# A change to a kernel

A Trainium2 kernel in Tile for eight cores. Each change is traced through the code before it is run; then its result is given, and at the end why.

## The inputs

From the reference program:

~~~python
kernel_name = 'mk_prb_d1_jaxref_r8_4fb7e9'
~~~

The reference program's inputs, by name, type and shape, before any split over the cores:

~~~text
L0_attn_x: bfloat16 [1, 2048, 128]
L0_attn_w_qkv: bfloat16 [3072, 128]
L0_attn_w_fproj: bfloat16 [64, 32]
L0_attn_b_fproj: bfloat16 [64]
L0_attn_w_out: bfloat16 [128, 1024]
L0_attn_b_out: bfloat16 [128]
L0_ffn_w_router: bfloat16 [8, 128]
L0_ffn_w_gate: bfloat16 [256, 128]
L0_ffn_w_down: bfloat16 [8, 128, 256]
~~~

## The kernel

This version passes the check below.

~~~python
import numpy as np
import ml_dtypes
from concourse import mybir
import concourse.bass as bass
from concourse.libnrt import PhysicalAddress
from concourse.replica_groups import get_dma_mask_from_physical, logical_to_physical_core_id
F = mybir.ActivationFunctionType
A = mybir.AluOpType
AX = mybir.AxisListType
BF = mybir.dt.bfloat16
F32 = mybir.dt.float32
N = 2048
D = 128
NT = 16
HD = 64
NE = 8
CAP = 320
EPS = 1e-5
def input_shard_spec():
    return {}
def _tables():
    bf = ml_dtypes.bfloat16
    pos = (np.arange(128)[None, :] * NT + np.arange(NT)[:, None]).reshape(-1).astype(np.float32)
    freqs = (10000.0 ** (-np.arange(0, HD, 2, dtype=np.float32) / HD)).astype(np.float32)
    ang = (pos[None, :] * freqs[:, None]).astype(np.float64)
    cos = np.repeat(np.cos(ang), 2, axis=0)
    sin = np.repeat(np.sin(ang), 2, axis=0)
    cs = np.stack([np.tile(cos, (2, 1)), np.tile(sin, (2, 1))], axis=1)
    ff = np.arange(1, 17, dtype=np.float64)
    fa = pos[None, :].astype(np.float64) * ff[:, None]
    four = np.concatenate([np.sin(fa), np.cos(fa), np.ones((1, N))], axis=0)
    ident = np.eye(128)
    tri = np.triu(np.ones((128, 128)), 1)
    return cs.astype(bf), four.astype(bf), np.concatenate([ident, tri], axis=1).astype(bf)
def _peers(arm):
    first = arm.logical - arm.logical % 8
    phys = [logical_to_physical_core_id(first + r, arm.node_id_4) for r in range(8)]
    return arm.logical % 8, arm.pa.phys, phys
def kernel(tc, ins, outs):
    nc = tc.nc
    x = ins["L0_attn_x"]
    wqkv = ins["L0_attn_w_qkv"]
    wf = ins["L0_attn_w_fproj"]
    bfp = ins["L0_attn_b_fproj"]
    wout = ins["L0_attn_w_out"]
    bout = ins["L0_attn_b_out"]
    wr = ins["L0_ffn_w_router"]
    wg = ins["L0_ffn_w_gate"]
    wd = ins["L0_ffn_w_down"]
    out = outs[0]
    cs_np, four_np, cm_np = _tables()
    cs_d = nc.inline_tensor(cs_np, name="rope_cs")
    four_d = nc.inline_tensor(four_np, name="fourier")
    cm_d = nc.inline_tensor(cm_np, name="cmats")
    PE, ACT = mybir.EngineType.PE, mybir.EngineType.Activation
    DVE, POOL = mybir.EngineType.DVE, mybir.EngineType.Pool
    with (
        tc.sbuf_pool(name="const", bufs=1) as cp,
        tc.sbuf_pool(name="work", bufs=2) as wk,
        tc.psum_pool(name="ps", bufs=2) as ps,
    ):
        nc.scalar.preload_act_table_set("natural_log_exp_and_others")
        log = []
        S = [ps.tile([128, 2, 512], F32, tag=f"s{k}", bufs=1, name=f"s{k}") for k in range(3)]
        O = ps.tile([128, 2, 512], F32, tag="o", bufs=1, name="o")
        turn = [0]
        def slot(dt=F32):
            t = S[turn[0] % 3]
            turn[0] += 1
            return t if dt == F32 else t[:].bitcast(dt)
        xt = cp.tile([128, 9, D], BF, name="xt")
        xb = cp.tile([128, 2, D], BF, name="xb")
        xv = x[0, :, :].rearrange("(p i) d -> p i d", i=NT)
        cm = cp.tile([128, 256], BF, name="cm")
        ident = cm[:, 0:128]
        tri = cm[:, 128:256]
        wqk = cp.tile([128, 3, D], BF, name="wqk")
        cs = cp.tile([128, 2, N], BF, name="cs")
        four = cp.tile([33, N], BF, name="four")
        wfs = cp.tile([64, 32], BF, name="wfs")
        wft = cp.tile([33, 128], BF, name="wft")
        wos = cp.tile([128, 8, D], BF, name="wos")
        wgs = cp.tile([128, 2, D], BF, name="wgs")
        wrs = cp.tile([8, D], BF, name="wrs")
        wds = cp.tile([128, NE, 256], BF, name="wds")
        bo = cp.tile([128, D], BF, name="bo")
        def ldx(c):
            nc.sync.dma_start(out=xt[:, 4 * c : 4 * c + 4, :], in_=xv[:, 4 * c : 4 * c + 4, :])
        def ldcs(c, q=nc.sync):
            q.dma_start(out=cs[:, :, 512 * c : 512 * c + 512], in_=cs_d[:, :, 512 * c : 512 * c + 512])
        ldx(0)
        apid = nc.scalar.partition_id()
        nc.scalar.dma_start(
            out=wqk[:],
            in_=wqkv[:, :].rearrange("(j o) d -> o j d", j=3)[bass.ds(apid * 128, 128), :, :],
        )
        nc.scalar.dma_start(out=xt[:, 8, :], in_=xv[:, bass.ds(apid + 8, 1), :].rearrange("p i d -> p (i d)"))
        ldx(1)
        nc.sync.dma_start(out=cm[:], in_=cm_d[:, :])
        ldcs(0)
        nc.sync.dma_start(out=wfs[:], in_=wf[:, :])
        nc.sync.dma_start(
            out=wft[32:33, :].rearrange("o (r d) -> o r d", r=2),
            in_=bfp[:].unsqueeze(0).unsqueeze(0).to_broadcast([1, 2, 64]),
        )
        nc.sync.dma_start(out=four[:], in_=four_d[:, :])
        ldcs(1)
        ldcs(2)
        ldcs(3)
        nc.sync.dma_start(out=wrs[:], in_=wr[:, :])
        nc.sync.dma_start(out=wgs[:], in_=wg[:, :].rearrange("(a o) d -> o a d", o=128))
        nc.sync.dma_start(out=wds[:], in_=wd[:, :, :].rearrange("e d h -> d e h"))
        spid = nc.sync.partition_id()
        nc.sync.dma_start(out=xb[:], in_=xv[:, bass.ds(spid * 2, 2), :])
        nc.sync.dma_start(out=bo[:], in_=bout[:].unsqueeze(0).to_broadcast([128, D]))
        nc.sync.dma_start(out=wos[:], in_=wout[:, :].rearrange("o (r d) -> o r d", d=128))
        vpid = nc.vector.partition_id()
        epsb = cp.tile([128, 1], F32, name="epsb")
        vaug = cp.tile([128, NT, 2, 65], BF, name="vaug")
        wT = cp.tile([128, 5, 128], BF, name="wT")
        st = cp.tile([128, 9, 6], F32, name="st")
        mv = cp.tile([128, 9, 2], F32, name="mv")
        rstd = cp.tile([128, 9], F32, name="rstd")
        xn = cp.tile([128, 9, D], BF, name="xn")
        xnT = cp.tile([128, N], BF, name="xnT")
        fenc = cp.tile([128, N], BF, name="fenc")
        qT = cp.tile([128, N], BF, name="qT")
        kT = cp.tile([128, N], BF, name="kT")
        recvA = cp.tile([128, 8, 256], BF, name="recvA")
        recvB = cp.tile([128, 8, 512], BF, name="recvB")
        resall = cp.tile([128, 8, 2, D], BF, name="resall")
        res = cp.tile([128, 2, D], BF, name="res")
        base = cp.tile([128, 2, D], F32, name="base")
        woT = cp.tile([128, 8, D], BF, name="woT")
        lgE = cp.tile([128, NT, NE], F32, name="lgE")
        comb = cp.tile([128, NT, NE], F32, name="comb")
        wrT = cp.tile([128, NE], BF, name="wrT")
        wgT = cp.tile([128, 256], BF, name="wgT")
        wdT = cp.tile([128, 2, NE, D], BF, name="wdT")
        nc.vector.memset(epsb[:], EPS)
        nc.gpsimd.memset(vaug[:, :, :, 64:65], 1.0)
        warm = cp.tile([128, 512], BF, name="warm")
        nc.vector.memset(warm[:], 0.0)
        nc.gpsimd.memset(resall[:].rearrange("p r j d -> p (r j d)").bitcast(F32), 0.0)
        nc.gpsimd.memset(recvA[:].rearrange("p r c -> p (r c)").bitcast(F32), 0.0)
        nc.gpsimd.memset(recvB[:].rearrange("p r c -> p (r c)").bitcast(F32), 0.0)
        def stats(c):
            for i in range(4 * c, 4 * c + 4):
                nc.vector.bn_stats(st[:, i, :], xt[:, i, :])
            for i in range(4 * c, 4 * c + 4):
                nc.vector.bn_aggr(mv[:, i, :], st[:, i, :])
        def rs(i0, i1):
            sl = slice(i0, i1)
            lv = wk.tile([128, i1 - i0], F32, name=f"lv{i1 - i0}")
            nc.scalar.activation(lv[:], mv[:, sl, 1], F.Ln, bias=epsb[:])
            nc.scalar.activation(rstd[:, sl], lv[:], F.Exp, scale=-0.5)
        def norm(i, eng):
            eng.tensor_scalar(
                xn[:, i, :], xt[:, i, :], mv[:, i, 0:1], rstd[:, i : i + 1], op0=A.subtract, op1=A.mult
            )
        def xtr_mm(dst, c):
            for j in range(4):
                nc.tensor.transpose(dst[:, 128 * j : 128 * j + 128], xn[:, 4 * c + j, :], ident)
        def fe_mm(dst, c):
            nc.tensor.matmul(dst, wft[:], four[:, 512 * c : 512 * c + 512], start=True, stop=True)
        def proj(ps_ap, j, sl):
            nc.tensor.matmul(ps_ap, wT[:, j, :], xnT[:, sl], start=True, stop=True)
        def rope_u(c, j, dst):
            sl = slice(512 * c, 512 * c + 512)
            pa = slot()
            proj(pa[:, 0, :], j, sl)
            proj(pa[:, 1, :], 3 + j, sl)
            t1 = wk.tile([128, 512], BF, name="t1")
            nc.vector.tensor_tensor(out=t1[:], in0=pa[:, 0, :], in1=cs[:, 0, sl], op=A.mult)
            t2 = wk.tile([128, 512], BF, name="t2")
            nc.vector.tensor_tensor(out=t2[:], in0=pa[:, 1, :], in1=cs[:, 1, sl], op=A.mult)
            t3 = wk.tile([128, 512], BF, name="t3")
            nc.vector.tensor_tensor(out=t3[:], in0=t1[:], in1=fenc[:, sl], op=A.add)
            nc.vector.tensor_tensor(out=dst[:, sl], in0=t3[:], in1=t2[:], op=A.add)
        def v_mm(dst, c):
            for j in range(4):
                i = 4 * c + j
                nc.tensor.matmul(
                    dst[:, 128 * j : 128 * j + 128], xnT[:, 128 * i : 128 * i + 128], wT[:, 2, :], start=True, stop=True
                )
        def v_out(src, c, copy):
            copy(vaug[:, 4 * c : 4 * c + 4, :, 0:64], src.rearrange("p (i h d) -> p i h d", i=4, h=2))
        def vproj(*cs_):
            pv = slot()
            for k, c in enumerate(cs_):
                v_mm(pv[:, k, :], c)
            for k, c in enumerate(cs_):
                v_out(pv[:, k, :], c, nc.vector.tensor_copy)
        BLOCKS = [(0, 4), (4, 4), (8, 4), (12, 2), (14, 1), (15, 1)]
        with (
            tc.collective(
                replica_groups=[list(range(8))], shared_outs=[recvA[:], recvB[:], resall[:], xnT[:, 1024:2048]], sems=6
            ) as cc,
            tc.manual_schedule(engines={PE, ACT, DVE, POOL}),
        ):
            sem_a, sem_r, sem_b, sem_x = cc.sems[0], cc.sems[1], cc.sems[2:5], cc.sems[5]
            def warmup(dst, n):
                for _ in range(n):
                    nc.tensor.matmul(dst, warm[:, 0:128], warm[:], start=True, stop=True)
            def bn(i):
                nc.vector.bn_stats(st[:, i, :], xt[:, i, :])
            def ag(i):
                nc.vector.bn_aggr(mv[:, i, :], st[:, i, :])
            def tt(out, in0, in1, op):
                nc.vector.tensor_tensor(out=out, in0=in0, in1=in1, op=op)
            warmup(O[:, 0, :], 8)
            for i in range(4):
                bn(i)
            for i in range(4):
                ag(i)
            rs(0, 4)
            for i in range(4, 7):
                bn(i)
            tw = slot(BF)[:, 0, :]
            x1 = slot(BF)
            tx, tf = x1[:, 0, :], x1[:, 1, :]
            for j in range(3):
                nc.tensor.transpose(tw[:, 128 * j : 128 * j + 128], wqk[:, j, :], ident)
            nc.tensor.transpose(tf[0:32, 0:64], wfs[:], ident[0:64, 0:64])
            warmup(O[:, 0, :], 1)
            for i in range(4):
                norm(i, nc.vector)
            nc.scalar.copy(wT[:, 0:3, :], tw[:, 0:384].rearrange("p (j d) -> p j d", j=3))
            src = tw[:, 0:256].rearrange("p (g i two) -> p g i two", g=4, two=2)
            dst = wT[:, 3:5, :].rearrange("p j (h two i) -> p (j h) two i", h=2, two=2)
            nc.scalar.mul(dst[:, :, 0, :], src[:, :, :, 1], -1.0)
            nc.scalar.copy(dst[:, :, 1, :], src[:, :, :, 0])
            xtr_mm(tx, 0)
            bn(7)
            bn(8)
            nc.vector.tensor_copy(xnT[:, 0:512], tx[:, 0:512])
            for i in range(4, 9):
                ag(i)
            for r in range(2):
                nc.vector.tensor_copy(wft[0:32, 64 * r : 64 * r + 64], tf[0:32, 0:64])
            rs(4, 9)
            pb = slot()
            pa = slot()
            proj(pa[:, 0, :], 0, slice(0, 512))
            proj(pb[:, 0, :], 3, slice(0, 512))
            proj(pa[:, 1, :], 1, slice(0, 512))
            proj(pb[:, 1, :], 4, slice(0, 512))
            fe_mm(O[:, 0, :], 0)
            v_mm(O[:, 1, :], 0)
            x1 = slot()
            warmup(x1[:, 1, :], 4)
            qb = wk.tile([128, 512], BF, name="qb", bufs=1)
            kb = wk.tile([128, 512], BF, name="kb", bufs=1)
            nc.scalar.copy(qb[:], pb[:, 0, :])
            nc.scalar.copy(kb[:], pb[:, 1, :])
            nc.scalar.copy(fenc[:, 0:512], O[:, 0, :])
            v_out(O[:, 1, :], 0, nc.scalar.copy)
            for i in range(6, 9):
                norm(i, nc.gpsimd)
            c1, c2, c3 = (cp.tile([128, 512], BF, name=f"c{k}") for k in range(3))
            d1, d2, d3 = (cp.tile([128, 512], BF, name=f"d{k}") for k in range(3))
            ka, kz = slice(0, 128), slice(128, 512)
            tt(c1[:], pa[:, 0, :], cs[:, 0, 0:512], A.mult)
            tt(d1[:, ka], pa[:, 1, ka], cs[:, 0, ka], A.mult)
            for i in range(4, 6):
                norm(i, nc.vector)
            tt(c2[:], qb[:], cs[:, 1, 0:512], A.mult)
            tt(d2[:, ka], kb[:, ka], cs[:, 1, ka], A.mult)
            tt(c3[:], c1[:], c2[:], A.add)
            tt(d3[:, ka], d1[:, ka], d2[:, ka], A.add)
            tt(qT[:, 0:512], c3[:], fenc[:, 0:512], A.add)
            tt(kT[:, ka], d3[:, ka], fenc[:, ka], A.add)
            tt(d1[:, kz], pa[:, 1, kz], cs[:, 0, kz], A.mult)
            tx = x1[:].bitcast(BF)[:, 0, :]
            xtr_mm(tx, 1)
            nc.vector.tensor_copy(xnT[:, 512:1024], tx[:, 0:512])
            tt(d2[:, kz], kb[:, kz], cs[:, 1, kz], A.mult)
            tt(d3[:, kz], d1[:, kz], d2[:, kz], A.add)
            tt(kT[:, kz], d3[:, kz], fenc[:, kz], A.add)
            def qk(b, t):
                i0, n = BLOCKS[b]
                k = 4 // n
                s = slot()
                for j in range(k):
                    for h in range(2):
                        kt = k * t + j
                        nc.tensor.matmul(
                            s[:, h, 128 * n * j : 128 * n * (j + 1)],
                            kT[64 * h : 64 * h + 64, 128 * kt : 128 * kt + 128],
                            qT[64 * h : 64 * h + 64, 128 * i0 : 128 * (i0 + n)],
                            start=True,
                            stop=True,
                        )
                p = wk.tile([128, 2, 512], BF, name="p", bufs=14)
                nc.scalar.activation(p[:], s[:], F.Exp, scale=0.125)
                return p
            def av(o, b, p, t):
                i0, n = BLOCKS[b]
                k = 4 // n
                for j in range(k):
                    kt = k * t + j
                    for h in range(2):
                        for u in range(n):
                            c = (j * n + u) * 128
                            nc.tensor.matmul(
                                o[:, h, 65 * u : 65 * u + 65],
                                p[:, h, c : c + 128],
                                vaug[:, kt, h, :],
                                start=(kt == 0 and u == 0),
                                stop=(kt == NT - 1),
                                skip_group_check=True,
                            )
            def finish_dve(b, o):
                i0, n = BLOCKS[b]
                rec = wk.tile([128, 2, n], F32, name=f"rec{n}")
                on = wk.tile([128, n, 2, 64], BF, name=f"on{n}")
                ov = o[:, :, 0 : 65 * n].rearrange("p h (u e) -> p h u e", e=65)
                nc.vector.reciprocal(rec[:], ov[:, :, :, 64])
                nc.vector.tensor_tensor(
                    out=on[:].rearrange("p u h d -> p h u d"),
                    in0=ov[:, :, :, 0:64],
                    in1=rec[:].unsqueeze(3).to_broadcast([128, 2, n, 64]),
                    op=A.mult,
                )
                return on
            def finish_pe(b, on):
                i0, n = BLOCKS[b]
                to = slot(BF)[:, 0, :]
                for u in range(n):
                    nc.tensor.transpose(
                        to[:, 128 * u : 128 * u + 128], on[:, u, :, :].rearrange("p h d -> p (h d)"), ident
                    )
                if b < 3:
                    oT = wk.tile([128, 512], BF, name="oT")
                    dst = oT[:]
                else:
                    c0 = 128 * (i0 - 12)
                    dst = recvB[:, 0, c0 : c0 + 128 * n]
                nc.vector.tensor_copy(dst, to[:, 0 : 128 * n])
                for arm in tc.SwitchCoreId([POOL]):
                    me, here, phys = _peers(arm)
                    if b < 3:
                        for half in range(2):
                            to_r = 2 * b + half
                            if to_r == me:
                                nc.gpsimd.tensor_copy(recvA[:, me, :], oT[:, 256 * half : 256 * half + 256])
                                inc = sum(
                                    get_dma_mask_from_physical(phys[r], here).bit_count() for r in range(8) if r != me
                                )
                                cc.wait_inc(sem_a, inc, acquire=[recvA[:]])
                            else:
                                pa = PhysicalAddress.from_phys(phys[to_r], node_id=arm.node_id_4)
                                cc.remote_dma(
                                    recvA[:, me, :],
                                    oT[:, 256 * half : 256 * half + 256],
                                    remote_sem=sem_a,
                                    pid=pa.pnc,
                                    routing_id=pa.rid,
                                    dma_engine_mask=get_dma_mask_from_physical(here, phys[to_r]),
                                )
                    elif me == 0:
                        inc = sum(get_dma_mask_from_physical(phys[r], here).bit_count() for r in range(1, 8))
                        cc.wait_inc(sem_b[b - 3], inc, acquire=[recvB[:, :, c0 : c0 + 128 * n]])
                    else:
                        pa = PhysicalAddress.from_phys(phys[0], node_id=arm.node_id_4)
                        cc.remote_dma(
                            recvB[:, me, c0 : c0 + 128 * n],
                            dst,
                            remote_sem=sem_b[b - 3],
                            pid=pa.pnc,
                            routing_id=pa.rid,
                            dma_engine_mask=get_dma_mask_from_physical(here, phys[0]),
                        )
            ov_out = out[0, :, :].rearrange("(p i) d -> p i d", i=NT)
            def project_own():
                pp = slot()[:, 0, :]
                for u in range(2):
                    for r in range(8):
                        nc.tensor.matmul(
                            pp[:, 128 * u : 128 * u + 128],
                            recvA[:, r, 128 * u : 128 * u + 128],
                            woT[:, r, :],
                            start=(r == 0),
                            stop=(r == 7),
                        )
                nc.vector.tensor_tensor(
                    out=res[:], in0=pp[:, 0:256].rearrange("p (u d) -> p u d", u=2), in1=base[:], op=A.add
                )
                for arm in tc.SwitchCoreId([POOL]):
                    me, here, phys = _peers(arm)
                    if me == 0:
                        nc.gpsimd.tensor_copy(resall[:, 0, :, :], res[:])
                        inc = sum(get_dma_mask_from_physical(phys[r], here).bit_count() for r in range(1, 8))
                        cc.wait_inc(sem_r, inc, acquire=[resall[:]])
                    else:
                        pa = PhysicalAddress.from_phys(phys[0], node_id=arm.node_id_4)
                        cc.remote_dma(
                            resall[:, me, :, :],
                            res[:],
                            remote_sem=sem_r,
                            pid=pa.pnc,
                            routing_id=pa.rid,
                            dma_engine_mask=get_dma_mask_from_physical(here, phys[0]),
                        )
                nc.sync.dma_start(out=ov_out[:, 0:12, :], in_=resall[:, 0:6, :, :].rearrange("p r j d -> p (r j) d"))
            def project(b):
                i0, n = BLOCKS[b]
                c0 = 128 * (i0 - 12)
                pp = slot()[:, 0, :]
                for u in range(n):
                    for r in range(8):
                        nc.tensor.matmul(
                            pp[:, 128 * u : 128 * u + 128],
                            recvB[:, r, c0 + 128 * u : c0 + 128 * u + 128],
                            woT[:, r, :],
                            start=(r == 0),
                            stop=(r == 7),
                        )
                fo = wk.tile([128, n, D], BF, name=f"fo{n}")
                nc.vector.tensor_tensor(
                    out=fo[:],
                    in0=pp[:, 0 : 128 * n].rearrange("p (u d) -> p u d", u=n),
                    in1=resall[:].rearrange("p r j d -> p (r j) d")[:, i0 : i0 + n, :],
                    op=A.add,
                )
                nc.sync.dma_start(out=ov_out[:, i0 : i0 + n, :], in_=fo[:])
            rt = {}
            def r_weights():
                tr = slot(BF)[:, 0, :]
                nc.tensor.transpose(tr[:, 0:8], wrs[:], ident[0:8, 0:8])
                for a in range(2):
                    nc.tensor.transpose(tr[:, 128 + 128 * a : 256 + 128 * a], wgs[:, a, :], ident)
                nc.vector.tensor_copy(wrT[:], tr[:, 0:8])
                nc.vector.tensor_copy(wgT[:], tr[:, 128:384])
            lg = cp.tile([128, NT, NE], F32, name="lg")
            mx = [cp.tile([128, NT], F32, name=f"m{k}") for k in range(2)]
            sel = cp.tile([128, NT, NE], BF, name="sel")
            eqs = [cp.tile([128, NT, NE], BF, name=f"eq{k}") for k in range(2)]
            rank = cp.tile([128, NE], BF, name="rank")
            for e in range(NE):
                nc.gpsimd.memset(rank[:, e : e + 1], float(NE - e))
            lg2 = cp.tile([128, NT, NE], F32, name="lg2")
            fmx = [cp.tile([128, NT], BF, name=f"fm{k}") for k in range(2)]
            def first_max(k, cur):
                eq, bc = eqs[k], [128, NT, NE]
                tt(eq[:], cur[:], mx[k][:].unsqueeze(2).to_broadcast(bc), A.is_ge)
                tt(eq[:], eq[:], rank[:].unsqueeze(1).to_broadcast(bc), A.mult)
                nc.vector.tensor_reduce(fmx[k][:], eq[:], axis=AX.X, op=A.max)
                tt(eq[:], eq[:], fmx[k][:].unsqueeze(2).to_broadcast(bc), A.is_equal)
            def r_logits():
                pl = slot()[:, 0, :]
                for i in range(NT):
                    nc.tensor.matmul(
                        pl[:, 8 * i : 8 * i + 8], xnT[:, 128 * i : 128 * i + 128], wrT[:], start=True, stop=True
                    )
                nc.vector.tensor_copy(lg[:], pl[:, 0:128].rearrange("p (i e) -> p i e", e=NE))
            def r_first():
                nc.vector.tensor_reduce(mx[0][:], lg[:], axis=AX.X, op=A.max)
                tt(lgE[:], lg[:], mx[0][:].unsqueeze(2).to_broadcast([128, NT, NE]), A.subtract)
                first_max(0, lg)
            def r_second():
                nc.scalar.activation(lgE[:], lgE[:], F.Exp)
                nc.vector.scalar_tensor_tensor(
                    out=lg2[:], in0=eqs[0][:], scalar=-1e30, in1=lg[:], op0=A.mult, op1=A.add
                )
                nc.vector.tensor_reduce(mx[1][:], lg2[:], axis=AX.X, op=A.max)
                first_max(1, lg2)
            def r_sum():
                nc.gpsimd.tensor_tensor(out=sel[:], in0=eqs[0][:], in1=eqs[1][:], op=A.add)
                inc = cp.tile([128, NT, NE], BF, name="inc")
                nc.gpsimd.memset(inc[:, 0, :], 0.0)
                for i in range(1, NT):
                    nc.gpsimd.tensor_tensor(out=inc[:, i, :], in0=inc[:, i - 1, :], in1=sel[:, i - 1, :], op=A.add)
                tot = cp.tile([128, NE], BF, name="tot")
                nc.gpsimd.tensor_tensor(out=tot[:], in0=inc[:, NT - 1, :], in1=sel[:, NT - 1, :], op=A.add)
                rt["v"] = (tot, inc, sel)
            def r_place():
                tot, inc, sel = rt["v"]
                pq = slot()[:, 0, :]
                nc.tensor.matmul(pq[:, 0:8], tri, tot[:], start=True, stop=True)
                room = cp.tile([128, NE], F32, name="room")
                nc.vector.tensor_copy(room[:], pq[:, 0:8])
                posn = cp.tile([128, NT, NE], F32, name="posn")
                nc.vector.tensor_tensor(
                    out=posn[:], in0=inc[:], in1=room[:].unsqueeze(1).to_broadcast([128, NT, NE]), op=A.add
                )
                nc.vector.scalar_tensor_tensor(
                    out=posn[:], in0=posn[:], scalar=float(CAP), in1=sel[:], op0=A.is_lt, op1=A.mult
                )
                gsum = cp.tile([128, NT], F32, name="gsum")
                nc.vector.tensor_reduce(gsum[:], lgE[:], axis=AX.X, op=A.add)
                nc.vector.tensor_tensor(out=comb[:], in0=lgE[:], in1=posn[:], op=A.mult)
                ksum = cp.tile([128, NT], F32, name="ksum")
                nc.vector.tensor_reduce(ksum[:], comb[:], axis=AX.X, op=A.add)
                nc.vector.scalar_tensor_tensor(
                    out=ksum[:], in0=gsum[:], scalar=1e-6, in1=ksum[:], op0=A.mult, op1=A.add
                )
                nc.vector.reciprocal(ksum[:], ksum[:])
                nc.vector.tensor_tensor(
                    out=comb[:], in0=comb[:], in1=ksum[:].unsqueeze(2).to_broadcast([128, NT, NE]), op=A.mult
                )
            def f_wd():
                td = slot(BF)
                for g in range(2):
                    for k in range(8):
                        a, e = k % 2, 4 * g + k // 2
                        nc.tensor.transpose(
                            td[:, g, 128 * k : 128 * k + 128], wds[:, e, 128 * a : 128 * a + 128], ident
                        )
                for g in range(2):
                    nc.vector.tensor_copy(
                        wdT[:, :, 4 * g : 4 * g + 4, :], td[:, g, :].rearrange("p (e a d) -> p a e d", a=2, d=128)
                    )
            hT = cp.tile([128, 2, 256], BF, name="hT")
            co = cp.tile([128, 2, NE], F32, name="co")
            sg = cp.tile([128, 512], F32, name="sg")
            hs = cp.tile([128, 512], F32, name="hs")
            def f_hidden():
                xo = cp.tile([128, 256], BF, name="xo")
                nc.vector.tensor_copy(xo[:], xnT[:, bass.ds(vpid * 256, 256)])
                nc.vector.tensor_tensor(
                    out=base[:],
                    in0=xb[:],
                    in1=bo[:].unsqueeze(1).to_broadcast([128, 2, D]),
                    op=A.add,
                )
                ph = slot()[:, 0, :]
                for a in range(2):
                    nc.tensor.matmul(
                        ph[:, 256 * a : 256 * a + 256], wgT[:, 128 * a : 128 * a + 128], xo[:], start=True, stop=True
                    )
                nc.scalar.activation(sg[:], ph[:], F.Exp, scale=-1.0)
                nc.vector.tensor_copy(hs[:], ph[:])
            def f_silu(k):
                sl = slice(128 * k, 128 * k + 128)
                if k == 0:
                    nc.gpsimd.tensor_scalar(sg[:], sg[:], 1.0, None, op0=A.add)
                nc.vector.reciprocal(sg[:, sl], sg[:, sl])
                nc.gpsimd.tensor_tensor(
                    out=hT[:].rearrange("p a t -> p (a t)")[:, sl], in0=hs[:, sl], in1=sg[:, sl], op=A.mult
                )
            def f_down(j):
                if j == 0:
                    nc.vector.tensor_copy(co[:], comb[:, bass.ds(vpid * 2, 2), :])
                py = slot()
                for g in range(2):
                    for a in range(2):
                        nc.tensor.matmul(
                            py[:, g, :],
                            hT[:, a, 128 * j : 128 * j + 128],
                            wdT[:, a, 4 * g : 4 * g + 4, :].rearrange("p e d -> p (e d)"),
                            start=(a == 0),
                            stop=(a == 1),
                        )
                for e in range(NE):
                    nc.vector.scalar_tensor_tensor(
                        out=base[:, j, :],
                        in0=py[:, e // 4, 128 * (e % 4) : 128 * (e % 4) + 128],
                        scalar=co[:, j, e : e + 1],
                        in1=base[:, j, :],
                        op0=A.mult,
                        op1=A.add,
                    )
            def wo():
                tq = slot(BF)[:, 0, :]
                for r in range(8):
                    nc.tensor.transpose(tq[:, 128 * r : 128 * r + 128], wos[:, r, :], ident)
                nc.vector.tensor_copy(woT[:].rearrange("p r d -> p (r d)"), tq[:])
            def fe_late():
                pf = slot()
                for k in range(2):
                    fe_mm(pf[:, k, :], 2 + k)
                nc.vector.tensor_copy(fenc[:, 1024:2048], pf[:].rearrange("p k c -> p (k c)"))
            mine = cp.tile([128, 128], BF, name="mine")
            def share():
                tm = slot(BF)
                nc.tensor.transpose(tm[:, 0, 0:128], xn[:, 8, :], ident)
                nc.vector.tensor_copy(mine[:], tm[:, 0, 0:128])
                every = xnT[:, 1024:2048].rearrange("p (r f) -> p r f", r=8)
                n = cc.remote_dma_broadcast_einops(every, mine[:], remote_sem=sem_x, repeat="R p f -> S p R f")
                cc.wait_inc(sem_x, n, acquire=[xnT[:, 1024:2048]])
            steps = [(b, t) for h in range(2) for b in range(2) for t in range(8 * h, 8 * h + 8)]
            steps += [(b, t) for b in range(2, len(BLOCKS)) for t in range(4 * BLOCKS[b][1])]
            where = {s: k for k, s in enumerate(steps)}
            av_order = sorted(steps)
            NS = len(steps)
            aux = []
            free = {}
            def at(w, f):
                free.setdefault(w, []).append(f)
            def ax(w, f):
                aux.append((w, f))
            def rope_ax(w, c, j, dst):
                ax(w, lambda: rope_u(c, j, dst))
            ax(2, share)
            ax(3, lambda: vproj(1))
            rope_ax(4, 1, 0, qT)
            ax(7, fe_late)
            rope_ax(9, 2, 1, kT)
            ax(11, lambda: vproj(2, 3))
            rope_ax(13, 3, 1, kT)
            ax(15, r_weights)
            ax(17, r_logits)
            at(18, r_first)
            at(21, r_second)
            at(23, r_sum)
            ax(19, f_wd)
            rope_ax(21, 2, 0, qT)
            ax(28, r_place)
            ax(30, f_hidden)
            for k in range(4):
                at(32 + k, lambda k=k: f_silu(k))
            rope_ax(36, 3, 0, qT)
            ax(38, lambda: f_down(0))
            ax(40, lambda: f_down(1))
            ax(42, wo)
            ax(55, project_own)
            o_of, p_of, fins = {}, {}, []
            state = {"qk": 0, "av": 0, "hold": 0}
            def ready(g):
                if len(log) < 3:
                    return True
                kind, v = log[-3]
                return v <= (g - 1 if kind == "qk" else g - 2)
            def do_qk():
                j = state["qk"]
                log.append(("qk", j))
                p_of[steps[j]] = qk(*steps[j])
                state["qk"] = j + 1
            def do_av(g):
                b, t = s = av_order[state["av"]]
                if t == 0:
                    o_of[b] = O
                av(o_of[b], b, p_of.pop(s), t)
                state["av"] += 1
                if t == 4 * BLOCKS[b][1] - 1:
                    on = finish_dve(b, o_of[b])
                    fins.append((g + 1, lambda b=b, on=on: finish_pe(b, on)))
                    state["hold"] = g + 2
            def av_ok(g):
                if state["av"] >= NS:
                    return False
                s = av_order[state["av"]]
                return where[s] < g and not (s[1] == 0 and g < state["hold"])
            do_qk()
            fe_mm(O[:, 0, :], 1)
            nc.scalar.copy(fenc[:, 512:1024], O[:, 0, :])
            log.append(("aux", 0))
            rope_u(1, 1, kT)
            do_qk()
            for g in range(NS):
                due = [q for q in (fins, aux) if q and q[0][0] <= g]
                if state["qk"] <= g + 1 and g + 1 < NS:
                    do_qk()
                    if not due and state["qk"] < NS and ready(g):
                        do_qk()
                for _ in range(2):
                    if av_ok(g):
                        do_av(g)
                if due and ready(g):
                    f = due[0].pop(0)[1]
                    log.append(("aux", g))
                    f()
                for f in free.get(g, ()):
                    f()
            assert not aux, len(aux)
            while state["av"] < NS:
                do_av(NS)
                while fins:
                    fins.pop(0)[1]()
            project(3)
            project(4)
            project(5)
~~~

## The check

Each version is built for the chip and then run in the instruction-level simulator with its race detector on. The run must end, and the outputs must be finite and agree with the reference within bounds. A version can fail by a data race, a semaphore race, a deadlock, NaN or inf, wrong values, a read of memory that it has not written, or a refusal by the build. The simulator fills memory that was never written with NaN and refuses most reads of bytes that still belong to an earlier tile. Tile gives a tile its slot at its first write; tiles of one tag take their slots in the order in which the code first writes them, while other ready work may be reordered; a deadlock over slots is found when the kernel is built.

## Change 1, to the kernel above

~~~diff
--- before.py
+++ after.py
@@ -60,13 +60,11 @@
         tc.psum_pool(name="ps", bufs=2) as ps,
     ):
         nc.scalar.preload_act_table_set("natural_log_exp_and_others")
-        log = []
         S = [ps.tile([128, 2, 512], F32, tag=f"s{k}", bufs=1, name=f"s{k}") for k in range(3)]
         O = ps.tile([128, 2, 512], F32, tag="o", bufs=1, name="o")
-        turn = [0]
+        pick = [0]
         def slot(dt=F32):
-            t = S[turn[0] % 3]
-            turn[0] += 1
+            t = S[pick[0]]
             return t if dt == F32 else t[:].bitcast(dt)
         xt = cp.tile([128, 9, D], BF, name="xt")
         xb = cp.tile([128, 2, D], BF, name="xb")
@@ -183,7 +181,9 @@
                 nc.tensor.matmul(
                     dst[:, 128 * j : 128 * j + 128], xnT[:, 128 * i : 128 * i + 128], wT[:, 2, :], start=True, stop=True
                 )
+        v_done = set()
         def v_out(src, c, copy):
+            v_done.add(c)
             copy(vaug[:, 4 * c : 4 * c + 4, :, 0:64], src.rearrange("p (i h d) -> p i h d", i=4, h=2))
         def vproj(*cs_):
             pv = slot()
@@ -217,6 +217,7 @@
             for i in range(4, 7):
                 bn(i)
             tw = slot(BF)[:, 0, :]
+            pick[0] = 1
             x1 = slot(BF)
             tx, tf = x1[:, 0, :], x1[:, 1, :]
             for j in range(3):
@@ -239,7 +240,9 @@
             for r in range(2):
                 nc.vector.tensor_copy(wft[0:32, 64 * r : 64 * r + 64], tf[0:32, 0:64])
             rs(4, 9)
+            pick[0] = 2
             pb = slot()
+            pick[0] = 0
             pa = slot()
             proj(pa[:, 0, :], 0, slice(0, 512))
             proj(pb[:, 0, :], 3, slice(0, 512))
@@ -247,6 +250,7 @@
             proj(pb[:, 1, :], 4, slice(0, 512))
             fe_mm(O[:, 0, :], 0)
             v_mm(O[:, 1, :], 0)
+            pick[0] = 1
             x1 = slot()
             warmup(x1[:, 1, :], 4)
             qb = wk.tile([128, 512], BF, name="qb", bufs=1)
@@ -499,36 +503,29 @@
                 nc.vector.tensor_tensor(
                     out=comb[:], in0=comb[:], in1=ksum[:].unsqueeze(2).to_broadcast([128, NT, NE]), op=A.mult
                 )
-            def f_wd():
+            def f_wd(g):
                 td = slot(BF)
-                for g in range(2):
-                    for k in range(8):
-                        a, e = k % 2, 4 * g + k // 2
-                        nc.tensor.transpose(
-                            td[:, g, 128 * k : 128 * k + 128], wds[:, e, 128 * a : 128 * a + 128], ident
-                        )
-                for g in range(2):
-                    nc.vector.tensor_copy(
-                        wdT[:, :, 4 * g : 4 * g + 4, :], td[:, g, :].rearrange("p (e a d) -> p a e d", a=2, d=128)
-                    )
+                for k in range(8):
+                    a, e = k % 2, 4 * g + k // 2
+                    nc.tensor.transpose(td[:, 0, 128 * k : 128 * k + 128], wds[:, e, 128 * a : 128 * a + 128], ident)
+                nc.vector.tensor_copy(
+                    wdT[:, :, 4 * g : 4 * g + 4, :], td[:, 0, :].rearrange("p (e a d) -> p a e d", a=2, d=128)
+                )
             hT = cp.tile([128, 2, 256], BF, name="hT")
             co = cp.tile([128, 2, NE], F32, name="co")
             sg = cp.tile([128, 512], F32, name="sg")
             hs = cp.tile([128, 512], F32, name="hs")
+            xo = cp.tile([128, 256], BF, name="xo")
+            hid = []
             def f_hidden():
-                xo = cp.tile([128, 256], BF, name="xo")
-                nc.vector.tensor_copy(xo[:], xnT[:, bass.ds(vpid * 256, 256)])
-                nc.vector.tensor_tensor(
-                    out=base[:],
-                    in0=xb[:],
-                    in1=bo[:].unsqueeze(1).to_broadcast([128, 2, D]),
-                    op=A.add,
-                )
                 ph = slot()[:, 0, :]
                 for a in range(2):
                     nc.tensor.matmul(
                         ph[:, 256 * a : 256 * a + 256], wgT[:, 128 * a : 128 * a + 128], xo[:], start=True, stop=True
                     )
+                hid.append(ph)
+            def f_exp():
+                ph = hid[0]
                 nc.scalar.activation(sg[:], ph[:], F.Exp, scale=-1.0)
                 nc.vector.tensor_copy(hs[:], ph[:])
             def f_silu(k):
@@ -538,6 +535,11 @@
                 nc.vector.reciprocal(sg[:, sl], sg[:, sl])
                 nc.gpsimd.tensor_tensor(
                     out=hT[:].rearrange("p a t -> p (a t)")[:, sl], in0=hs[:, sl], in1=sg[:, sl], op=A.mult
+                )
+            def f_own():
+                nc.vector.tensor_copy(xo[:], xnT[:, bass.ds(vpid * 256, 256)])
+                nc.gpsimd.tensor_tensor(
+                    out=base[:], in0=xb[:], in1=bo[:].unsqueeze(1).to_broadcast([128, 2, D]), op=A.add
                 )
             def f_down(j):
                 if j == 0:
@@ -552,15 +554,16 @@
                             start=(a == 0),
                             stop=(a == 1),
                         )
-                for e in range(NE):
-                    nc.vector.scalar_tensor_tensor(
-                        out=base[:, j, :],
-                        in0=py[:, e // 4, 128 * (e % 4) : 128 * (e % 4) + 128],
-                        scalar=co[:, j, e : e + 1],
-                        in1=base[:, j, :],
-                        op0=A.mult,
-                        op1=A.add,
-                    )
+                ye = cp.tile([128, NE, D], F32, name=f"ye{j}")
+                nc.vector.tensor_tensor(
+                    out=ye[:],
+                    in0=py[:].rearrange("p g (e d) -> p (g e) d", d=D),
+                    in1=co[:, j, :].unsqueeze(2).to_broadcast([128, NE, D]),
+                    op=A.mult,
+                )
+                for n in (4, 2, 1):
+                    nc.gpsimd.tensor_tensor(out=ye[:, 0:n, :], in0=ye[:, 0:n, :], in1=ye[:, n : 2 * n, :], op=A.add)
+                nc.gpsimd.tensor_tensor(out=base[:, j, :], in0=base[:, j, :], in1=ye[:, 0, :], op=A.add)
             def wo():
                 tq = slot(BF)[:, 0, :]
                 for r in range(8):
@@ -573,9 +576,12 @@
                 nc.vector.tensor_copy(fenc[:, 1024:2048], pf[:].rearrange("p k c -> p (k c)"))
             mine = cp.tile([128, 128], BF, name="mine")
             def share():
-                tm = slot(BF)
-                nc.tensor.transpose(tm[:, 0, 0:128], xn[:, 8, :], ident)
-                nc.vector.tensor_copy(mine[:], tm[:, 0, 0:128])
+                pv = slot()
+                tm = pv[:].bitcast(BF)
+                v_mm(pv[:, 0, :], 1)
+                nc.tensor.transpose(tm[:, 1, 0:128], xn[:, 8, :], ident)
+                nc.vector.tensor_copy(mine[:], tm[:, 1, 0:128])
+                v_out(pv[:, 0, :], 1, nc.vector.tensor_copy)
                 every = xnT[:, 1024:2048].rearrange("p (r f) -> p r f", r=8)
                 n = cc.remote_dma_broadcast_einops(every, mine[:], remote_sem=sem_x, repeat="R p f -> S p R f")
                 cc.wait_inc(sem_x, n, acquire=[xnT[:, 1024:2048]])
@@ -588,45 +594,66 @@
             free = {}
             def at(w, f):
                 free.setdefault(w, []).append(f)
-            def ax(w, f):
-                aux.append((w, f))
+            def ax(w, f, hold=2, then=()):
+                aux.append((w, f, hold, then))
             def rope_ax(w, c, j, dst):
                 ax(w, lambda: rope_u(c, j, dst))
-            ax(2, share)
-            ax(3, lambda: vproj(1))
-            rope_ax(4, 1, 0, qT)
-            ax(7, fe_late)
-            rope_ax(9, 2, 1, kT)
-            ax(11, lambda: vproj(2, 3))
-            rope_ax(13, 3, 1, kT)
-            ax(15, r_weights)
-            ax(17, r_logits)
-            at(18, r_first)
-            at(21, r_second)
-            at(23, r_sum)
-            ax(19, f_wd)
-            rope_ax(21, 2, 0, qT)
-            ax(28, r_place)
-            ax(30, f_hidden)
-            for k in range(4):
-                at(32 + k, lambda k=k: f_silu(k))
-            rope_ax(36, 3, 0, qT)
-            ax(38, lambda: f_down(0))
-            ax(40, lambda: f_down(1))
-            ax(42, wo)
+            mine = cp.tile([128, 128], BF, name="mine")
+            def share():
+                pv = slot()
+                tm = pv[:].bitcast(BF)
+                v_mm(pv[:, 0, :], 1)
+                nc.tensor.transpose(tm[:, 1, 0:128], xn[:, 8, :], ident)
+                nc.vector.tensor_copy(mine[:], tm[:, 1, 0:128])
+                v_out(pv[:, 0, :], 1, nc.vector.tensor_copy)
+                every = xnT[:, 1024:2048].rearrange("p (r f) -> p r f", r=8)
+                n = cc.remote_dma_broadcast_einops(every, mine[:], remote_sem=sem_x, repeat="R p f -> S p R f")
+                cc.wait_inc(sem_x, n, acquire=[xnT[:, 1024:2048]])
+            steps = [(b, t) for h in range(2) for b in range(2) for t in range(8 * h, 8 * h + 8)]
+            steps += [(b, t) for b in range(2, len(BLOCKS)) for t in range(4 * BLOCKS[b][1])]
+            where = {s: k for k, s in enumerate(steps)}
+            av_order = sorted(steps)
+            NS = len(steps)
+            rope_ax(0, 1, 0, qT)
+            ax(3, share)
+            ax(5, fe_late)
+            rope_ax(7, 2, 1, kT)
+            ax(10, lambda: vproj(2, 3))
+            rope_ax(12, 3, 1, kT)
+            rope_ax(14, 2, 0, qT)
+            rope_ax(16, 3, 0, qT)
+            ax(18, r_weights)
+            ax(20, r_logits, 2, ((1, r_first), (4, r_second), (6, r_sum)))
+            ax(22, lambda: f_wd(0))
+            ax(24, lambda: f_wd(1))
+            ax(27, wo, 2, ((1, f_own),))
+            ax(30, f_hidden, 3, ((1, f_exp), *((3 + k, lambda k=k: f_silu(k)) for k in range(4))))
+            ax(33, r_place)
+            ax(40, lambda: f_down(0))
+            ax(42, lambda: f_down(1))
             ax(55, project_own)
             o_of, p_of, fins = {}, {}, []
             state = {"qk": 0, "av": 0, "hold": 0}
-            def ready(g):
-                if len(log) < 3:
-                    return True
-                kind, v = log[-3]
-                return v <= (g - 1 if kind == "qk" else g - 2)
-            def do_qk():
+            free_at = [0, 1, 0]
+            def claim(g, until):
+                k = min(range(3), key=lambda k: free_at[k])
+                if free_at[k] > g:
+                    return False
+                pick[0] = k
+                free_at[k] = until
+                return True
+            def do_qk(g, force):
                 j = state["qk"]
-                log.append(("qk", j))
+                if not claim(1000 if force else g, j + 1):
+                    return False
                 p_of[steps[j]] = qk(*steps[j])
                 state["qk"] = j + 1
+                return True
+            def filler():
+                for h in range(2):
+                    nc.tensor.matmul(
+                        O[:, h, 260:512], warm[:, 0:128], warm[:, 0:252], start=False, stop=True, skip_group_check=True
+                    )
             def do_av(g):
                 b, t = s = av_order[state["av"]]
                 if t == 0:
@@ -635,39 +662,48 @@
                 state["av"] += 1
                 if t == 4 * BLOCKS[b][1] - 1:
                     on = finish_dve(b, o_of[b])
-                    fins.append((g + 1, lambda b=b, on=on: finish_pe(b, on)))
+                    fins.append((g + 2, lambda b=b, on=on: finish_pe(b, on), 2, ()))
                     state["hold"] = g + 2
             def av_ok(g):
                 if state["av"] >= NS:
                     return False
                 s = av_order[state["av"]]
-                return where[s] < g and not (s[1] == 0 and g < state["hold"])
-            do_qk()
+                return where[s] < g and (s[0] > 2 or s[1] // 4 in v_done) and not (s[1] == 0 and g < state["hold"])
+            pick[0] = 2
+            p_of[steps[0]] = qk(*steps[0])
             fe_mm(O[:, 0, :], 1)
             nc.scalar.copy(fenc[:, 512:1024], O[:, 0, :])
-            log.append(("aux", 0))
+            pick[0] = 0
             rope_u(1, 1, kT)
-            do_qk()
+            pick[0] = 1
+            p_of[steps[1]] = qk(*steps[1])
+            state["qk"] = 2
+            free_at[:] = [2, 2, 1]
             for g in range(NS):
                 due = [q for q in (fins, aux) if q and q[0][0] <= g]
                 if state["qk"] <= g + 1 and g + 1 < NS:
-                    do_qk()
-                    if not due and state["qk"] < NS and ready(g):
-                        do_qk()
-                for _ in range(2):
-                    if av_ok(g):
-                        do_av(g)
-                if due and ready(g):
-                    f = due[0].pop(0)[1]
-                    log.append(("aux", g))
+                    do_qk(g, True)
+                if not due and state["qk"] <= g + 2 and state["qk"] < NS:
+                    do_qk(g, False)
+                n = 0
+                while n < 2 and av_ok(g):
+                    do_av(g)
+                    n += 1
+                if n == 0 and 2 < g < NS - 1:
+                    filler()
+                if due and claim(g, g + due[0][0][2]):
+                    w, f, hold, then = due[0].pop(0); print("AUX",g,w,hold)
                     f()
+                    for dw, f2 in then:
+                        at(g + dw, f2)
                 for f in free.get(g, ()):
                     f()
             assert not aux, len(aux)
             while state["av"] < NS:
                 do_av(NS)
                 while fins:
+                    pick[0] = (pick[0] + 1) % 3
                     fins.pop(0)[1]()
-            project(3)
-            project(4)
-            project(5)
+            for b in range(3, 6):
+                pick[0] = (pick[0] + 1) % 3
+                project(b)
~~~

### Trace

1. The diff in order.
   - `turn`/`log` become `pick`, so `slot()` returns `S[pick[0]]`. Tags s0..s2 hold two banks each, and `o` holds two.
   - `v_done` records the V chunks that have been emitted.
   - Explicit picks are set before the early slots.
   - `f_wd` is split per g. `xo` is hoisted, and `f_hidden`, `f_exp` and `f_own` are separated.
   - `f_down` gets `ye0`/`ye1` (f32 [128,8,128]), with GpSimd adds.
   - `share` gains V chunk 1 and is defined twice, as are `mine` and `steps`.
   - There is a new aux table with hold/then, `claim`, `do_qk(g, force)`, `filler` into `O[:, h, 260:512]`, an `av_ok` gate and a new loop. `finish_pe` is due at g+2, and the tail rotates `pick`.

2. Early slots. The old turns 0,1,2,3,4 gave S0,S1,S2,S0,S1. The new picks are tw 0, x1 1, pb 2, pa 0, x1 1. The next old turns, 5, 6 and 7, gave S2,S0,S1, and the new ones are qk 2, rope 0, qk 1. These are identical.

3. Duplicates. Is `mine` allocated twice with bufs=1 a slot deadlock? The first tile belongs only to the first `share`, which is rebound before any call, so it is never written and takes no slot. The second is written by `tensor_copy(mine[:], tm[:, 1, 0:128])`. `steps` is recomputed with the same 64 entries.

4. Loop by hand, starting from `free_at=[2,2,1]`, qk=2.
   - g=0: claim fails (1>0).
   - g=1: forced j=2 on S2, giving [2,2,3]; av 0; claim fails.
   - g=2: j=3 on S0, giving [4,2,3]; rope q1 on S1, giving [4,4,3].
   - g=3: j=4 on S2; claim fails.
   - g=4: j=5 on S0, share on S1, giving [6,6,5].
   - The pattern repeats: fe_late at 6, rope k2 at 8, vproj(2,3) at 10, rope k3 at 12, rope q2 at 14, rope q3 at 16, r_weights 18, r_logits 20, f_wd 22 and 24. After trip g, qk stands at g+2.

5. Are operands ready for each qk?
   - Step 8 (block 1, qT 512:1024) is issued at g=7, after rope q1 at 2.
   - Step 16 (kt 8) is issued at g=15, after rope k2 at 8.
   - Step 20 (kt 12) comes at 19, after 12.
   - Step 32 needs qT chunk 2 (14), and step 48 needs chunk 3 (16).
   - fenc 1024:2048 comes from fe_late at 6, before rope k2. xnT 1024:2048 is acquired by `cc.wait_inc(sem_x, n, acquire=...)` in share at 4, before its first reader. All are written first.

6. Is V read before it is written? (0,4) runs at g=5, and share at g=4 did `v_out(...,1,...)`. The gate `s[1] // 4 in v_done` guards it. Blocks 3..5 skip the gate, but start at g=50, long after chunks 2,3 at 10. In share, v_mm fills bank 0 and the transpose fills bank 1 of the bitcast pair, so nothing overlaps.

7. The `p` tiles, bufs=14. Av stalls from g=9 to 16, because (0,8) has where 16. At g=25 the live ones are j=8..15 and 24..26, eleven. At g=26 j=27 makes twelve before two av free theirs. After (1,15) at g=33 about six are live when (2,0) starts at 35. Never above 14, so the Activation queue does not wait on an av that stands behind it.

8. A held PSUM value: `hid.append(ph)` is read one trip later by f_exp. Can a forced qk take that slot, since `claim(1000, ...)` ignores busy slots?
   - g=26: fins (block 0 finished at 24, due 26) takes S1. g=27: wo fails. g=28: wo on S1, with f_own at 29.
   - g=30: j=31 on S0, giving [32,30,31]; f_hidden on S1 until 33, giving [32,33,31].
   - g=31: forced j=32 picks S2 (31), giving [32,33,33]; the unforced claim fails on 32. f_exp then reads S1 intact.
   - S1 is first retaken at g=33.

   The hold covers the read.

9. `then` order. r_first 21, r_second 24, r_sum 26, r_place 33: `rt["v"]`, `lgE` and `sel` exist by then. f_own at 29 writes `xo` and `base` before f_hidden at 30. f_silu runs at 33..36, and f_down only from 40, after comb at 33. wdT is complete at 24 and woT at 28.

10. `f_down`. The rearrange `p g (e d) -> p (g e) d` has strides 512 and 128 with four e per g, so it merges cleanly and expert 4g+e matches `wdT`. VectorE has one PSUM input (`py`) and one SBUF broadcast. The GpSimd adds touch only `ye` and `base`, both SBUF. The Trainium skill's PSUM page forbids GpSimd any PSUM operand; none occurs, in f_own either. The tree 4,2,1 sums all eight, and each add writes exactly the range it reads first. Consecutive GpSimd instructions stay on the same partitions, hence the same cores. Growth is 8 KiB per partition on a total far under the limit.

11. `filler`. Warm is zeros, written by memset. It writes columns 260..511, while av uses 0..259 (65·4). `start=False` clears no bits, so block 0's partial sums in the stall g=9..16 survive. The PSUM page says such a matmul overwrites where the bit is clear and adds elsewhere; both leave av columns alone, and nobody reads 260..511 after. At g=25, is VectorE still reading O in finish_dve? Same tile and bank, so the tile framework's bank tracker makes PE wait for that read. The earlier ScalarE read of O into fenc is likewise tracked.

12. Cross-core. finish_pe(0) at 26 precedes r_sum on the Pool queue, so r_sum waits for peers' block 0. Peers' finish_pe(0) needs only av, not r_sum or r_place. Core 0's wait needs core 1's first-half send, which core 1 issues before its own wait. Semaphore counts are unchanged. Block 2 ends at g=48 with finish at 50, before project_own at 55 or later.

13. Tail. Block 3 ends at 56, block 4 at 60, and block 5 starts at 62. Its last av runs after the loop, where `while fins` drains everything before project(3..5). Each uses its slot at once, so the rotated `pick` loses nothing. `print` only logs on the host.

14. Nothing found leads to a failure. The riskiest new access is the PSUM value held in `hid` across a forced claim, closed by `free_at[k] = until` with hold 3 and the g=31 state [32,33,31], which picks S2. The next is filler, closed by disjoint columns, zeros and the tracked bank. The forecast is a pass, with small residual doubt about filler.

Verdict before the run: it passes the check (chance of passing: 84 in 100).

### Result

The version passed the check.

## Why change 1 passed

A near version read memory that it had not written, or went out of bounds:

~~~text
concourse.bass_interp.WorkerFailure: Worker process crashed during simulation: 1 (exit code 1), 2 (exit code 1), 3 (exit code 1), 4 (exit code 1), 5 (exit code 1), 6 (exit code 1), 7 (exit code 1), 8 (exit code 1)
Worker 1 raised RuntimeError: Attempt to read data for sbuf tensor vaug_146 (id: 20) accessed memory that's partially uninitialized
(The other workers' errors are in this exception's `raised`, and on stderr.)
~~~

From that version to this one (the hunks that bear on the fault; one other is left out):

~~~diff
--- before.py
+++ after.py
@@ -182,5 +182,7 @@
                     dst[:, 128 * j : 128 * j + 128], xnT[:, 128 * i : 128 * i + 128], wT[:, 2, :], start=True, stop=True
                 )
+        v_done = set()
         def v_out(src, c, copy):
+            v_done.add(c)
             copy(vaug[:, 4 * c : 4 * c + 4, :, 0:64], src.rearrange("p (i h d) -> p i h d", i=4, h=2))
         def vproj(*cs_):
@@ -575,7 +577,10 @@
             mine = cp.tile([128, 128], BF, name="mine")
             def share():
-                tm = slot(BF)
-                nc.tensor.transpose(tm[:, 0, 0:128], xn[:, 8, :], ident)
-                nc.vector.tensor_copy(mine[:], tm[:, 0, 0:128])
+                pv = slot()
+                tm = pv[:].bitcast(BF)
+                v_mm(pv[:, 0, :], 1)
+                nc.tensor.transpose(tm[:, 1, 0:128], xn[:, 8, :], ident)
+                nc.vector.tensor_copy(mine[:], tm[:, 1, 0:128])
+                v_out(pv[:, 0, :], 1, nc.vector.tensor_copy)
                 every = xnT[:, 1024:2048].rearrange("p (r f) -> p r f", r=8)
                 n = cc.remote_dma_broadcast_einops(every, mine[:], remote_sem=sem_x, repeat="R p f -> S p R f")
@@ -593,10 +598,13 @@
                 aux.append((w, f, hold, then))
             def rope_ax(w, c, j, dst):
-                ax(w, lambda: rope_u(c, j, dst), 3)
+                ax(w, lambda: rope_u(c, j, dst))
             mine = cp.tile([128, 128], BF, name="mine")
             def share():
-                tm = slot(BF)
-                nc.tensor.transpose(tm[:, 0, 0:128], xn[:, 8, :], ident)
-                nc.vector.tensor_copy(mine[:], tm[:, 0, 0:128])
+                pv = slot()
+                tm = pv[:].bitcast(BF)
+                v_mm(pv[:, 0, :], 1)
+                nc.tensor.transpose(tm[:, 1, 0:128], xn[:, 8, :], ident)
+                nc.vector.tensor_copy(mine[:], tm[:, 1, 0:128])
+                v_out(pv[:, 0, :], 1, nc.vector.tensor_copy)
                 every = xnT[:, 1024:2048].rearrange("p (r f) -> p r f", r=8)
                 n = cc.remote_dma_broadcast_einops(every, mine[:], remote_sem=sem_x, repeat="R p f -> S p R f")
@@ -608,8 +616,7 @@
             NS = len(steps)
             rope_ax(0, 1, 0, qT)
-            ax(1, share)
-            ax(2, lambda: vproj(1))
+            ax(3, share)
             ax(5, fe_late)
-            rope_ax(8, 2, 1, kT)
+            rope_ax(7, 2, 1, kT)
             ax(10, lambda: vproj(2, 3))
             rope_ax(12, 3, 1, kT)
@@ -662,5 +669,5 @@
                     return False
                 s = av_order[state["av"]]
-                return where[s] < g and not (s[1] == 0 and g < state["hold"])
+                return where[s] < g and (s[0] > 2 or s[1] // 4 in v_done) and not (s[1] == 0 and g < state["hold"])
             pick[0] = 2
             p_of[steps[0]] = qk(*steps[0])
~~~

The place most easily broken is V chunk 1. `av` multiplies `p` by `vaug[:, kt, h, :]`, and only `v_out` fills columns 0:64; the early `memset` fills column 64 alone. Now `share` does `v_out(pv[:, 0, :], 1, nc.vector.tensor_copy)`. With the printed claims it is emitted at g=4, and step (0,4) is first consumed at g=5. The gate `(s[0] > 2 or s[1] // 4 in v_done)` makes that order independent of when a slot frees: `v_done.add(c)` happens in the same call that emits the copy, and Tile then orders the matmul after it.

The near version had no gate. `share` was due at 1, `vproj(1)` at 2 behind it in one list, and ropes held a slot for 3 trips. An aux runs only `if due and claim(...)`, so a refused claim moved `vproj(1)` later while `av_ok` asked only for `where[s] < g`. Replaying that table with the claim code as printed, the rope runs at g=2, `share` at 5 and `vproj(1)` at 7, but av (0,4) at 5. A read emitted before its write has no dependency on it, so it meets unwritten bytes: the message's "vaug_146 ... partially uninitialized", column 64 being written and 0:64 not. Kt 4 is the likely tile; the message names none. The rule comes from the message and the code's emission order.

On a chip. No chip run of this version is shown, and a pass in the simulator leaves that open.

The trace in hindsight. The forecast was right. Step 6 decided it: `share` at g=4 before (0,4) at 5, plus the gate.

Step 12 is false: "Core 0's wait needs core 1's first-half send, which core 1 issues before its own wait", and "r_sum waits for peers' block 0". `cc.wait_inc` executes nothing by default; later accesses of the `acquire=` buffers wait, such as `project_own`'s reads of `recvA`, and `r_sum` touches none of these buffers.

Step 7's peak is right: (0,15) is consumed at 24, so at g=26 the live ones are j=8..15 and 24..27, twelve, before av (1,0) and (1,1) free two. Its "about six" at g=35 is five, j=32..36.

Step 4's "After trip g, qk stands at g+2" first fails at g=37: there no aux is due and S2 is free, so an unforced `do_qk` also issues j=39 and qk stands at g+3. This only issues scores earlier, and the count of live `p` tiles stays far below 14.

The pass settles the doubt about the filler.

To carry over. When fillers move to a slot-claiming schedule that can postpone them, replay the claims and check that each producer is emitted before its first consumer, or that a gate tied to the producer's emission holds the consumer back.
